# A change to a kernel

A Trainium2 kernel in raw Bass. Each change is traced through the code before it is run; then its result is given, and at the end why.

## The inputs

The reference program's inputs, by name, type and shape:

~~~text
L0_attn_x: float32 [1, 4096, 256]
L0_attn_ln_gamma: float32 [256]
L0_attn_ln_beta: float32 [256]
L0_attn_W_up: float32 [256, 256]
L0_attn_b_up: float32 [256]
L0_attn_conv_w: float32 [128, 1, 3]
L0_attn_conv_b: float32 [128]
L0_attn_W_delta: float32 [128, 128]
L0_attn_b_delta: float32 [128]
L0_attn_W_B: float32 [128, 64]
L0_attn_W_C: float32 [128, 64]
L0_attn_A_log: float32 [128, 64]
L0_attn_D: float32 [128]
L0_attn_W_down: float32 [128, 256]
L0_attn_b_down: float32 [256]
L0_ffn_gate: float32 [256, 8]
L0_ffn_experts_w1: float32 [8, 256, 1024]
L0_ffn_experts_w2: float32 [8, 1024, 256]
L0_ffn_experts_w3: float32 [8, 256, 1024]
~~~

## The kernel

This version passes the check below. Parts that the changes do not touch are left out, as marked.

~~~python
from contextlib import ExitStack
import numpy as np
import concourse.bass as bass
from concourse import mybir
P = 128
T, D, E, I, N = 4096, 256, 8, 1024, 64
NT = T // P
CH = 512
NC = T // CH
TC = CH // P
# ... lines 11 to 24 stand in the diff
TR = 4
H_RING, P_RING, B_RING, D_RING = 8, 8, 2, 4
EARLY_SETS, SETS = 3, 7
YH_RING = 6
EPS = 1e-5
F32, F32R, I32, U32 = mybir.dt.float32, mybir.dt.float32r, mybir.dt.int32, mybir.dt.uint32
# ... lines 31 to 54 stand in the diff
            for h in range(2):
# ... lines 56 to 63 stand in the diff
    by_pair[PAIR_COUNT] = [("down", NC - 1, 0), ("down", NC - 1, 1)]
# ... lines 65 to 71 stand in the diff
    work = [[] for _ in range(PAIR_COUNT)]
# ... lines 73 to 79 stand in the diff
                      dvec, w_dn, b_dn, gate, w_all, c_ident, c_upper, c_pick, c_win, c_first,
                      c_start, c_token, out):
    with ExitStack() as ctx:
        def sb(name, shape, dt=F32):
            return ctx.enter_context(nc.sbuf_tensor(name, shape, dt))
# ... lines 85 to 91 stand in the diff
        b_rep = sb("b_rep", [P, T])
        c_rep = sb("c_rep", [P, NC, CH + 2])
        spare = sb("spare", [P, 7, CH])
        wring = sb("wring", [P, KS, WROW])
        arena = sb("arena", [P, 24 * CH])
        stack = sb("stack", [P, 2, 2, CH], F32R)
        pick = sb("pick", [P, 2 * QUADS, P], F32R)
        sr = sb("sr", [P, 2, CH])
# ... lines 100 to 119 stand in the diff
        wbc = sb("wbc", [P, 2, P])
        wdn = sb("wdn", [P, D])
        vec = sb("vec", [P, 12])
        half = sb("half", [P, 5])
# ... lines 124 to 128 left out
        row_i = sb("row_i", [P, TILES], I32)
        new_i = sb("new_i", [P, TILES], I32)
# ... lines 131 to 133 left out
        ones, first, start, token = (hid[:, 3, a:b] for a, b in ((0, P), (P, P + E), (P + E, P + E + TILES),
                                                                 (P + E + TILES, P + E + TILES + NT)))
        gsb = hid[:, 3, 2 * P - 2 * E:2 * P].rearrange("p (h e) -> p h e", h=2)
        w_in = ue[:, :, 0:P]
# ... lines 138 to 144 stand in the diff
        stat = ring[:, 14, 0:6 * NT].rearrange("p (n k) -> p n k", k=6)
        mv = ring[:, 14, 192:192 + 2 * NT].rearrange("p (n k) -> p n k", k=2)
        rs, ve, root, ve2, root2 = (ring[:, 14, 256 + NT * k:256 + NT * (k + 1)] for k in range(5))
        def small(k, n=NT * E):
            return ring[:, 16 + k // 2, (k % 2) * 256:(k % 2) * 256 + n]
        def columns(b):
# ... lines 151 to 157 stand in the diff
            return range(EARLY + 2 * s, min(EARLY + 2 * s + 2, BATCHES))
        def stage(name):
            return spare[:, dict(thl=0, hi=0, thr=1, du=1, u=2, cv=3, ex=3, ln=4, lo=4, dlt=5, wm=6)[name], :]
        def of_chunk(rep, c, at):
            return rep[:, :, :].rearrange("p c t -> p (c t)")[:, c * (CH + 2) + at:c * (CH + 2) + at + CH]
# ... lines 163 to 180 left out
        banks = [ctx.enter_context(nc.psum_tensor(f"bank{i}", [P, 512], F32)) for i in range(8)]
        a_bank, du_bank, y_bank = banks[0:2], banks[2:4], banks[4]
        gu_bank, o_bank = banks[5:7], banks[7]
        def last_bank(c, h):
            return banks[2 * (c % 2) + h]
        def bank_of(turn):
            return gu_bank[NUMBER[turn] % 2]
        def product_bank(c, kind):
            return bank_of((kind, c, 0)) if c else banks[dict(conv=3, delta=0, b=1, c=2)[kind]]
        s_x = [sem(f"s_x{i}") for i in range(4)]
        s_first, s_cst, s_ones, s_mask, s_pick, s_xst = (sem(k) for k in ("s_first", "s_cst", "s_ones", "s_mask", "s_pick", "s_xst"))
        s_setup, s_aneg, s_norm1, s_yh, s_stat, s_root = (sem(k) for k in ("s_setup", "s_aneg", "s_norm1", "s_yh", "s_stat", "s_root"))
        s_xtr, s_xev, s_ytr, s_yev = (sem(k) for k in ("s_xtr", "s_xev", "s_ytr", "s_yev"))
# ... lines 194 to 200 stand in the diff
        s_dl = [sem(f"s_dl{i}") for i in range(D_RING)]
        s_sel, s_exp, s_bm, s_scan = (sem(k) for k in ("s_sel", "s_exp", "s_bm", "s_scan"))
        s_carry, s_hc, s_red, s_gated = (sem(k) for k in ("s_carry", "s_hc", "s_red", "s_gated"))
        s_dn, s_add, s_bias = (sem(k) for k in ("s_dn", "s_add", "s_bias"))
        s_w = [sem(f"s_w{i}") for i in range(KS)]
        s_xg, s_tr = sem("s_xg"), sem("s_tr")
        s_gu, s_xgT, s_th, s_gt, s_ue, s_hid = (sem(k) for k in ("s_gu", "s_xgT", "s_th", "s_gt", "s_ue", "s_hid"))
        s_o, s_oev = sem("s_o"), sem("s_oev")
        s_res = sem("s_res")
        s_ld = [sem(f"s_ld{k}") for k in range(NC)]
        s_again = sem("s_again")
        s_st = [sem(f"s_st{k}") for k in range(4)]
        s_f, s_tf, s_mix, s_fin = (sem(k) for k in ("s_f", "s_tf", "s_mix", "s_fin"))
        CONSTS = 19
        KD, KS_P = 5, 6
        STORES = 16 * 3
        def ge(eng, s, n):
            if n > 0:
                eng.wait_ge(s, n)
        block = ctx.enter_context(nc.Block())
        @block.sync
        def _(sp):
            sp.dma_start(ident[:, :], c_ident).then_inc(s_first, 16)
            sp.dma_start(gsb[:, :, :], gate.rearrange("(h p) e -> p h e", p=P)).then_inc(s_first, 16)
            sp.dma_start(token[:, :], c_token).then_inc(s_first, 16)
# ... lines 226 to 228 left out
            for dst, src in ((cpick, c_pick), (upper, c_upper), (win[:, :], c_win.rearrange("(c n) w -> n c w", c=2)),
# ... lines 230 to 236 left out
                sp.dma_start(dst, src).then_inc(s_cst, 16)
            for q in range(4):
                sp.wait_ge(s_norm1, 2 * q + 2)
                sp.dma_start(xn_d[1024 * q:1024 * q + 1024, :].rearrange("(n p) c -> p n c", p=P),
                             xn[:, 8 * q:8 * q + 8, :]).then_inc(s_xst, 16)
            def store_parts(c):
                sp.wait_ge(s_dlt, (c + 1) * KD)
                sp.dma_start(delta_d[:, cols(c)], stage("dlt")).then_inc(s_partd, 16)
                for n, name in enumerate(("hi", "lo")):
                    sp.dma_start(parts_d[n, :, cols(c)], stage(name)).then_inc(s_partd, 16)
            def load_stack(c):
                sp.wait_ge(s_partd, STORES * (c + 1))
                ge(sp, s_sel, PAIRS * (c - 1))
# ... lines 250 to 266 stand in the diff
                    sp.dma_start(result_rows(c, m),
                                 results[m * T + c * CH:m * T + (c + 1) * CH, :].rearrange("(n p) c -> p n c", p=P)
                                 ).then_inc(s_ld[c], 16)
            store_parts(0)
            load_stack(0)
            for s in range(PAIR_COUNT):
                c, at = s // PAIRS, s % PAIRS
                for name, cc, r in WORK[s]:
                    if name == "store":
                        store_parts(cc)
                    elif name == "stack":
                        load_stack(cc)
# ... lines 279 to 291 stand in the diff
                    sp.wait_ge(s_bm, (NC - 1) * PAIRS)
                    sp.wait_ge(s_hc, (NC - 1) * PAIRS)
                    sp.wait_ge(s_partd, STORES * NC)
                    sp.wait_ge(s_red, QUADS * (NC - 1) + 1)
                    for c in range(NC):
                        sp.dma_start(x_again[c], x[0, cols(c), :].rearrange("(n p) c -> p n c", p=P)).then_inc(s_again, 16)
            sp.wait_ge(s_gated, NC)
            sp.wait_ge(s_carry, NC * QUADS)
            for c in range(EARLY_SETS, SETS):
                load_results(c)
            for c in range(NC):
                sp.wait_ge(s_fin, 2 * c + 2)
                sp.dma_start(out[0, cols(c), :].rearrange("(n p) c -> p n c", p=P), out_rows(c)).then_inc(s_st[c % 4], 16)
                if c + SETS < NC:
                    load_results(c + SETS)
            for k in range(4):
                sp.wait_ge(s_st[k], 16 * NC // 4)
        @block.gpsimd
        def _(pool):
            pool.wait_ge(s_mask, 2)
            pool.wait_ge(s_cst, 16 * CONSTS)
            chosen = cpick.rearrange("p (a c) -> p a c", c=2).unsqueeze(2).broadcast_to([P, QUADS, N, 2])
            for part in range(2):
                ins = pool.tensor_scalar(pick[:, part * QUADS:(part + 1) * QUADS, :].rearrange("p a (n c) -> p a n c", c=2),
                                         chosen, mask[:, part:part + 1], None, ALU.mult)
# ... lines 317 to 333 stand in the diff
                    pool.wait_ge(s_bcev, 2 * c + 2)
                pool.wait_ge(s_scan, s + 1)
                ge(pool, s_red, (s - P_RING) // 4 + 1)
                pool.tensor_tensor(p_ring[:, s % P_RING, :], h_ring[:, s % H_RING, :], of_chunk(c_rep, c, 2),
                                   ALU.mult).then_inc(s_hc, 1)
            def bias_rows(c):
# ... lines 340 to 359 stand in the diff
                    if turn == "rows" and i + 1 < TILES:
                        gather_rows(i + 1)
                    elif turn == "step":
                        hidden(i, k)
            def silu_of_left(c):
                pool.wait_ge(s_sig, c + 1)
                if c:
                    pool.wait_ge(s_red, QUADS * (c - 1) + 1)
                pool.tensor_tensor(stage("u"), stage("thl"), stage("cv"), ALU.mult).then_inc(s_u, 1)
            def gate_of_right(c):
                pool.wait_ge(s_sig, c + 1)
                ge(pool, s_dn, 2 * (c - 1))
                pool.tensor_tensor(sr[:, c % 2, :], stage("thr"), b_rep[:, cols(c)], ALU.mult).then_inc(s_sr, 1)
            def delta_sum(c, part):
                base = KD * c
                if part == 0:
                    pool.wait_ge(s_sp, KS_P * c + 5)
                    pool.tensor_tensor(stage("dlt"), stage("dlt"), stage("ln"), ALU.add).then_inc(s_dlt, 1)
                elif part == 1:
                    pool.wait_ge(s_sp, KS_P * c + 6)
                    pool.tensor_tensor(stage("wm"), stage("wm"), stage("ex"), ALU.subtract).then_inc(s_dlt, 1)
                elif part == 2:
                    pool.wait_ge(s_dlt, base + 2)
                    pool.tensor_tensor(stage("dlt"), stage("dlt"), stage("wm"), ALU.subtract).then_inc(s_dlt, 1)
                else:
                    pool.wait_ge(s_dlt, base + 3)
                    pool.wait_ge(s_u, c + 1)
                    pool.tensor_tensor(stage("du"), stage("dlt"), stage("u"), ALU.mult).then_inc(s_dlt, 1)
            def low_part(c):
                pool.wait_ge(s_hi, c + 1)
                pool.tensor_tensor(stage("lo").bitcast(F32R), stage("du"), stage("hi"), ALU.subtract).then_inc(s_dlt, 1)
# ... lines 391 to 398 left out
            for s in range(PAIR_COUNT):
# ... lines 400 to 410 left out
                for name, c, r in WORK[s]:
# ... lines 412 to 416 left out
                        delta_sum(c, r)
                    elif name == "low":
                        low_part(c)
# ... lines 420 to 425 stand in the diff
        @block.scalar
        def _(act):
            for q in range(4):
# ... lines 429 to 457 left out
            def evict_halves(c):
                left, right = (banks[2], banks[3]) if c == 0 else (o_bank, gu_bank[0])
                act.wait_ge(s_lr, c + 1)
                act.activation(c_rep[:, c, 2:CH + 2], left[:, :], ACT.Identity, bias=vec[:, 4:5])
                if c < NC - 1:
                    act.activation(c_rep[:, c + 1, 0:2], left[:, CH - 2:CH], ACT.Identity, bias=vec[:, 4:5])
# ... lines 464 to 470 stand in the diff
                act.activation(stage("thl"), stage("cv"), ACT.Tanh)
                act.activation(stage("thr"), b_rep[:, cols(c)], ACT.Tanh).then_inc(s_tanh, 1)
            def sigmoids(c):
                act.wait_ge(s_tanh, c + 1)
                act.activation(stage("thl"), stage("thl"), ACT.Identity, bias=1.0)
                act.activation(stage("thr"), stage("thr"), ACT.Identity, bias=1.0).then_inc(s_sig, 1)
            def softplus(c, part):
                if part == 0:
                    act.wait_ge(s_dp, c + 1)
                    act.activation(stage("ex"), product_bank(c, "delta")[:, :], ACT.Abs, bias=vec[:, 10:11]).then_inc(s_sp, 1)
                    act.activation(stage("dlt"), product_bank(c, "delta")[:, :], ACT.Relu, bias=vec[:, 10:11]).then_inc(s_sp, 1)
                elif part == 1:
                    act.wait_ge(s_sp, KS_P * c + 1)
                    act.activation(stage("ex"), stage("ex"), ACT.Exp, scale=-1.0).then_inc(s_sp, 1)
                elif part == 2:
                    act.wait_ge(s_sp, KS_P * c + 3)
                    act.activation(stage("wm"), stage("ex"), ACT.Identity, bias=1.0).then_inc(s_sp, 1)
                    act.activation(stage("ln"), stage("ex"), ACT.Ln, bias=1.0).then_inc(s_sp, 1)
                else:
                    act.wait_ge(s_sp, KS_P * c + 4)
                    act.activation(stage("wm"), stage("wm"), ACT.Identity, bias=-1.0).then_inc(s_sp, 1)
            def high_part(c):
                act.wait_ge(s_dlt, KD * c + 4)
                act.activation(stage("hi").bitcast(F32R), stage("du"), ACT.Copy).then_inc(s_hi, 1)
            def evict_b(c):
                act.wait_ge(s_bc, 2 * c + 1)
                act.wait_ge(s_sr, c + 1)
                act.activation(b_rep[:, cols(c)], product_bank(c, "b")[:, :], ACT.Copy).then_inc(s_bcev, 1)
            def evict_c(c):
                act.wait_ge(s_bc, 2 * c + 2)
                act.activation(of_chunk(c_rep, c, 2), product_bank(c, "c")[:, :], ACT.Copy).then_inc(s_bcev, 1)
            def load_delta(s):
                c, ch = s // PAIRS, 32 * (s % 4) + 2 * ((s % PAIRS) // 4)
                if s % PAIRS == 0:
                    act.wait_ge(s_partd, STORES * (c + 1))
                ge(act, s_exp, s - D_RING + 1)
                act.dma_start(dl_ring[:, s % D_RING, :], delta_d[ch:ch + 2, cols(c)].unsqueeze(0).broadcast_to([N, 2, CH])
# ... lines 508 to 531 stand in the diff
                act.activation(carry[:, 4 * k:4 * k + 4], h_ring[:, r:r + 4, CH - 1], ACT.Copy).then_inc(s_carry, 1)
            def turns(here):
# ... lines 534 to 541 stand in the diff
                        evict_b(i)
                    elif turn == "c":
                        evict_c(i)
                    elif turn == "step":
# ... lines 546 to 552 stand in the diff
            evict_columns(0)
            evict_halves(0)
            scale_rows(2)
# ... lines 556 to 577 left out
            for s in range(PAIR_COUNT):
# ... lines 579 to 582 left out
                act.activation(a_bank[s % 2][:, :], dl_ring[:, s % D_RING, :], ACT.Exp,
                               scale=a_neg[:, s % PAIRS:s % PAIRS + 1]).then_inc(s_exp, 1)
# ... lines 585 to 596 left out
                        high_part(c)
                if s % 4 == 1 and s >= 5:
                    save_carry((s - 5) // 4)
# ... lines 600 to 605 stand in the diff
                act.wait_ge(s_f, c + 1)
                ge(act, s_fin, 2 * (c - 1))
                for h in range(2):
                    act.activation(last_bank(c, h)[:, :].rearrange("p (n c) -> p n c", c=D),
                                   half_rows(result_rows(c, 0), h), ACT.Tanh, scale=0.5).then_inc(s_tf, 1)
        @block.vector
        def _(v):
# ... lines 613 to 619 left out
            v.tensor_reduce(quarter[:, :], ident[:, :].rearrange("p (r k) -> p r k", k=32), AX.X, ALU.max).then_inc(s_mask, 1)
# ... lines 621 to 651 left out
            v.tensor_tensor(mask[:, :], quarter[:, 0:2], quarter[:, 2:4], ALU.add).then_inc(s_mask, 1)
# ... lines 653 to 657 left out
            v.tensor_scalar(half[:, 4:5], vec[:, 5:6], 0.5, None, ALU.mult).then_inc(s_setup, 1)
# ... lines 659 to 665 left out
            v.tensor_scalar(a_neg[:, :], a_neg[:, :], -1.0, None, ALU.mult).then_inc(s_setup, 1)
# ... lines 667 to 678 left out
            apart, ratio = small(3, NT), small(4, NT)
# ... lines 680 to 690 left out
            v.tensor_tensor(apart, m2, m1, ALU.subtract).then_inc(s_rex, 1)
            v.tensor_tensor(msk.rearrange("p (e n) -> p n e", n=NT), ne(hot1), ne(hot2), ALU.add).then_inc(s_cnt, 1)
# ... lines 693 to 696 left out
            v.wait_ge(s_cnt, 2)
            v.wait_ge(s_ones, 1)
            link(v.tensor_tensor_scan(out=incl, data0=small(11), data1=banks[7][:, 256:512], initial=0.0,
# ... lines 700 to 706 stand in the diff
            link(v.tensor_scalar(pad, need, float(SLOT), None, ALU.mult))
            link(v.tensor_tensor_scan(out=ends, data0=ones[:, 0:E], data1=pad, initial=0.0, op0=ALU.mult, op1=ALU.add))
            link(v.tensor_tensor(shift, ends, pad, ALU.subtract))
# ... lines 710 to 718 stand in the diff
            whole = ring[:, 17, 320:320 + 2 * NT].rearrange("p (k n) -> p k n", k=2).bitcast(U32)
            link(v.tensor_copy(whole, slot_hi))
            link(v.tensor_scalar(whole, whole, P - 1, None, ALU.bitwise_and))
# ... lines 722 to 728 left out
            for k in range(2):
                ins = v.tensor_scalar(goal[:, k, :], token[:, :], float(k * T + 1), None, ALU.add)
            ins.then_inc(s_slot, 1)
# ... lines 732 to 748 stand in the diff
                                       op0=ALU.add, op1=ALU.add).then_inc(s_placed, 1)
                v.wait_ge(s_placed, 3)
                v.tensor_copy(dest[:, :], place[:, :]).then_inc(s_placed, 1)
                v.wait_ge(s_placed, 4)
# ... lines 753 to 760 stand in the diff
            link(v.tensor_scalar(new, te2, float(E), None, ALU.is_lt))
            link(v.tensor_copy(live_i[:, :], new))
            link(v.tensor_scalar(te2, te2, float(E - 1), float(KS), ALU.min, ALU.mult))
# ... lines 764 to 766 left out
            v.tensor_copy(new_i[:, :], new).then_inc(s_table, 1)
            v.wait_ge(s_table, 1)
            def mult(s):
# ... lines 770 to 774 left out
                v.tensor_tensor(b_ring[:, s % B_RING, :], du_bank[s % 2][:, :], b_rep[:, cols(c)], ALU.mult).then_inc(s_bm, 1)
            def scan(s):
# ... lines 777 to 779 left out
                ge(v, s_hc, s - H_RING + 1)
                ge(v, s_carry, (s - H_RING) // 4 + 1)
                v.tensor_tensor_scan(out=h_ring[:, s % H_RING, :], data0=a_bank[s % 2][:, :],
# ... lines 783 to 800 stand in the diff
                rows = xn[:, c * TC + 2 * h:c * TC + 2 * h + 2, 0:D]
                v.tensor_tensor(rows, rows, bank_of(("down", c, h))[:, :].rearrange("p (n c) -> p n c", c=D), ALU.add
                                ).then_inc(s_add, 1)
            for s in range(PAIR_COUNT):
# ... lines 805 to 812 left out
                c, at = s // PAIRS, s % PAIRS
                if c and at == 5:
                    gate_chunk(c - 1)
                if s:
# ... lines 817 to 822 stand in the diff
            def mix(c):
                chain = [last_bank(c, h)[:, :].rearrange("p (n c) -> p n c", c=D) for h in range(2)]
                v.wait_ge(s_add, 2 * c + 2)
                ge(v, s_st[c % 4], 16 * (c // 4))
                for h in range(2):
                    v.wait_ge(s_tf, 2 * c + h + 1)
                    v.scalar_tensor_tensor(out=chain[h], in0=chain[h], scalar=1.0, in1=half_rows(result_rows(c, 0), h),
                                           op0=ALU.add, op1=ALU.mult).then_inc(s_mix, 1)
                for h in range(2):
                    v.wait_ge(s_mix, 4 * c + h + 1)
                    v.scalar_tensor_tensor(out=chain[h], in0=chain[h], scalar=0.5,
                                           in1=half_rows(xn[:, c * TC:(c + 1) * TC, :], h),
                                           op0=ALU.mult, op1=ALU.mult).then_inc(s_mix, 1)
                for h in range(2):
                    v.wait_ge(s_mix, 4 * c + h + 3)
                    v.tensor_tensor(half_rows(out_rows(c), h), chain[h], half_rows(x_again[c], h), ALU.add).then_inc(s_fin, 1)
# ... lines 839 to 845 left out
        def _(pe):
# ... lines 847 to 866 left out
            def transpose_y(c):
# ... lines 868 to 872 left out
                else:
                    pe.wait_ge(s_lrev, c)
# ... lines 875 to 885 left out
            def product(c, kind):
                if kind == "conv":
                    pe.wait_ge(s_lrev, c + 1)
# ... lines 889 to 891 left out
                    ins.then_inc(s_cv, 1)
                    return
                if kind == "delta":
                    pe.wait_ge(s_u, c + 1)
                w = wdl[:, :] if kind == "delta" else wbc[:, "bc".index(kind), :]
                pe.matmul(product_bank(c, kind)[:, :], w, stage("u"), start=True, stop=True).then_inc(s_dp if kind == "delta" else s_bc, 1)
# ... lines 898 to 906 left out
            pe.wait_ge(s_lrev, 1)
            for kind in ("conv", "delta", "b", "c"):
                product(0, kind)
            def place_batch(b):
# ... lines 911 to 917 stand in the diff
            for b in range(EARLY):
                place_batch(b)
            pe.wait_ge(s_pick, 1)
            pe.wait_ge(s_table, 1)
            live = {}
            def if_live(tile, products, bank, done):
# ... lines 924 to 930 left out
                with pe.Else():
                    pe.matmul(bank[:, 0:2], ident[:, :], ident[:, 0:2], start=True, stop=True).then_inc(done, 1)
            def reduce_quad(q):
# ... lines 934 to 937 left out
                if i == 0:
                    ge(pe, s_gated, q // QUADS)
                    pe.wait_ge(s_u, q // QUADS + 1)
                    pe.matmul(y_bank[:, :], taps[:, 3, :], stage("u"), start=True, stop=False, skip_group_check=True)
                for g in range(4):
                    ins = pe.matmul(y_bank[32 * g:32 * g + 32, :], win[:, 30 - 2 * i:62 - 2 * i],
                                    p_ring[:, (4 * q + g) % P_RING, :], start=False, stop=(i == QUADS - 1),
                                    skip_group_check=True)
                ins.then_inc(s_red, 1)
            def down(c, h):
                pe.wait_ge(s_gated, c + 1)
                for n in range(2):
                    ins = pe.matmul(bank_of(("down", c, h))[:, n * D:(n + 1) * D], sr[:, c % 2, (2 * h + n) * P:(2 * h + n + 1) * P],
# ... lines 951 to 987 stand in the diff
                c, g, i16 = s // PAIRS, s % 4, (s % PAIRS) // 4
                if s % PAIRS == 0:
                    pe.wait_ge(s_stack[c % 2], 32 * (c // 2 + 1))
# ... lines 991 to 994 left out
            def bank_free(n):
                if n < 2:
                    pe.wait_ge(s_lrev, NC)
# ... lines 998 to 1010 stand in the diff
                    pe.wait_ge(s_bcev, 2 * t + 1 + "bc".index(kind))
            def turns(here):
# ... lines 1013 to 1019 stand in the diff
                        transpose_rows(t)
                    elif kind == "step":
                        gate_and_up(t, k)
# ... lines 1023 to 1041 left out
def kernel(**inputs):
# ... lines 1043 to 1045 left out
    at, ff = "L0_attn_", "L0_ffn_"
# ... lines 1047 to 1051 left out
    arrays = dict(
# ... lines 1053 to 1058 left out
        w_all=np.concatenate([np.stack([w1, w3], 3).reshape(E * KS, P, 4 * P),
# ... lines 1060 to 1073 left out
~~~

## The check

Each version is built for the chip and then run in the instruction-level simulator with its race detector on. The run must end, and the outputs must be finite and agree with the reference within bounds. A version can fail by a data race, a semaphore race, a deadlock, NaN or inf, wrong values, a read of memory that it has not written, or a refusal by the build. The simulator fills memory that was never written with NaN and refuses most reads of bytes that still belong to an earlier tile. The race detector takes semaphore waits and drains, with what follows from them, as order. Queue order serves between TensorE's matmuls and transposes, except in the row-tile case below; on another engine it does not order a compute instruction's write after an earlier compute instruction's read, whatever the distance. It also counts as data races, when nothing orders them, two engines on one PSUM bank and 32-partition quadrant, reads included; two matmuls from different row tiles of one tiling mode into one bank and quadrant; and two Pool instructions in which different Q7 cores both read or both write the same 16 partitions, the cores being counted from each operand's start partition. A wait on an engine's compute instruction covers its earlier compute instructions. Most reads of SBUF or PSUM bytes last written under another tensor's name are refused, padding included.

## Change 1, to the kernel above

~~~diff
--- before.py
+++ after.py
@@ -11,14 +11,14 @@
 PAIRS = P // 2
 QUADS = PAIRS // 4
 PAIR_COUNT = NC * PAIRS
-SLOT = 256
-SH = SLOT // P
+SLOT = P
 FULL = 2 * T // SLOT
 TILES = FULL + E - 1
 KS = I // P
+STEPS = KS // 2
+SW = 2 * SLOT
 WROW = 2 * 2 * P + D
 BLOCKS = 2 * NT
-HALVES = TILES * SH
 BATCH = 4
 BATCHES = BLOCKS // BATCH
 EARLY = 8
@@ -31,24 +31,29 @@
 ALU, ACT, AX = mybir.AluOpType, mybir.ActivationFunctionType, mybir.AxisListType
 MOE_FIRST = 16
 PLACED_AT = 6
-TILE_PAIRS = 12
-WORK_AFTER = dict(tanh=("conv", 1), sigmoid=("conv", 2), silu=("conv", 3), right=("conv", 4), exp=("delta", 2), ln=("delta", 3),
+LONG_TILES = 67
+LONG, SHORT = 7, 5
+STEP_PAIR, OUT_PAIR, ROWS_PAIR = ((0, 2, 4, 5), (0, 1, 2, 3)), ((3, 6, 8, 8), (4, 4, 6, 6)), (6, 2)
+LOAD_OF = dict(step=4, out=2, rows=1, down=2, delta=2, b=2, c=2)
+WORK_AFTER = dict(conv=("pairs", 14), tanh=("pairs", 17), sigmoid=("pairs", 18), silu=("pairs", 19), right=("pairs", 20),
+                  exp=("delta", 2), ln=("delta", 3),
                   less=("delta", 4), sum=("delta", 5), round=("delta", 10), low=("delta", 11), store=("delta", 13),
                   stack=("delta", 17))
-WORK_PARTS = dict(sum=4)
+WORK_PARTS = dict(sum=4, conv=3)
 BIAS_AT = 61
 def turns_by_pair():
     by_pair = [[] for _ in range(PAIR_COUNT + 1)]
     by_pair[MOE_FIRST - 1].append(("rows", 0, 0))
     for i in range(TILES):
-        first = MOE_FIRST + TILE_PAIRS * i
-        for k in range(KS):
-            by_pair[first + 3 * (k // 2) + k % 2].append(("step", i, k))
-            by_pair[first + 3 * (k // 2) + 5].append(("out", i, k))
+        first = MOE_FIRST + LONG * min(i, LONG_TILES) + SHORT * max(i - LONG_TILES, 0)
+        form = int(i >= LONG_TILES)
         if i + 1 < TILES:
-            by_pair[first + 8].append(("rows", i + 1, 0))
+            by_pair[first + ROWS_PAIR[form]].append(("rows", i + 1, 0))
+        for j in range(STEPS):
+            by_pair[first + STEP_PAIR[form][j]].append(("step", i, j))
+            by_pair[first + OUT_PAIR[form][j]].append(("out", i, j))
     def next_free(s):
-        return next(p for p in range(s, PAIR_COUNT) if all(kind == "out" for kind, i, k in by_pair[p]))
+        return next(p for p in range(s, PAIR_COUNT) if sum(LOAD_OF[kind] for kind, i, j in by_pair[p]) <= 2)
     for c in range(NC):
         if c > 0:
             at = PAIRS * c + 6
@@ -56,8 +61,8 @@
                 at = next_free(at)
                 by_pair[at].append(("down", c - 1, h))
         if c + 1 < NC:
-            at = PAIRS * c + 14
-            for kind, apart in (("conv", 6), ("delta", 3), ("b", 3), ("c", 0)):
+            at = PAIRS * c + 21
+            for kind, apart in (("delta", 3), ("b", 3), ("c", 0)):
                 at = next_free(at)
                 by_pair[at].append((kind, c + 1, 0))
                 at += apart
@@ -65,7 +70,7 @@
     return by_pair
 BY_PAIR = turns_by_pair()
 PAIR_OF = {t: s for s, here in enumerate(BY_PAIR) for t in here}
-RESULTS_AT = min(PAIR_OF[("out", TILES - 1, KS - 1)] + 8, PAIR_COUNT - 1)
+RESULTS_AT = min(PAIR_OF[("out", TILES - 1, STEPS - 1)] + 8, PAIR_COUNT - 1)
 TURNS = [t for here in BY_PAIR for t in here if t[0] != "out"]
 NUMBER = {t: i for i, t in enumerate(TURNS)}
 def work_by_pair():
@@ -73,7 +78,8 @@
     for c in range(1, NC):
         for name, (kind, after) in WORK_AFTER.items():
             for r in range(WORK_PARTS.get(name, 1)):
-                work[PAIR_OF[(kind, c, 0)] + after + r].append((name, c, r))
+                first = PAIRS * (c - 1) if kind == "pairs" else PAIR_OF[(kind, c, 0)]
+                work[first + after + r].append((name, c, r))
     return work
 WORK = work_by_pair()
 def mamba_and_experts(nc, x, gam, bet, w_up, b_up, conv_w, conv_b, w_dl, b_dl, w_b2, w_c2, a_log,
@@ -85,7 +91,7 @@
         def sem(name):
             return ctx.enter_context(nc.semaphore(name))
         xn_d = nc.dram_tensor("xn_d", [T, D], F32).ap()
-        results = nc.dram_tensor("results", [2 * T + HALVES * P, D], F32).ap()
+        results = nc.dram_tensor("results", [2 * T + TILES * P, D], F32).ap()
         delta_d = nc.dram_tensor("delta_d", [P, T], F32).ap()
         parts_d = nc.dram_tensor("parts_d", [2, P, T], F32).ap()
         xn = sb("xn", [P, NT, D])
@@ -100,20 +106,20 @@
         taps = sb("taps", [P, 4, P])
         carry = sb("carry", [P, PAIRS])
         a_neg = sb("a_neg", [P, PAIRS])
-        xg = sb("xg", [P, SH, D])
-        dest = sb("dest", [P, HALVES], U32)
-        source = sb("source", [P, HALVES], U32)
-        weight = sb("weight", [P, HALVES])
-        place = sb("place", [P, HALVES])
+        xg = sb("xg", [P, 2, D])
+        dest = sb("dest", [P, TILES], U32)
+        source = sb("source", [P, TILES], U32)
+        weight = sb("weight", [P, TILES])
+        place = sb("place", [P, TILES])
         iota = sb("iota", [P, P])
-        halves = sb("halves", [P, HALVES])
+        tiles = sb("tiles", [P, TILES])
         beyond = sb("beyond", [P, 1])
-        xgT = sb("xgT", [P, 2, 2, SLOT])
-        o_sb = sb("o_sb", [P, SH, D])
-        th = sb("th", [P, SLOT])
-        gt = sb("gt", [P, 2, SLOT])
-        ue = sb("ue", [P, 2, SLOT])
-        hid = sb("hid", [P, 4, SLOT])
+        xgT = sb("xgT", [P, 4, 2, SLOT])
+        o_sb = sb("o_sb", [P, 2, D])
+        th = sb("th", [P, SW])
+        gt = sb("gt", [P, 2, SW])
+        ue = sb("ue", [P, 2, SW])
+        hid = sb("hid", [P, 4, SW])
         ident = sb("ident", [P, P])
         win = sb("win", [P, 62])
         wdl = sb("wdl", [P, P])
@@ -138,7 +144,7 @@
         yh = wring[:, :, :].rearrange("p k c -> p (k c)").rearrange("p (n c) -> p n c", c=D)
         prob, slot_hi, slot_lo, goal = (route[:, 2 * k:2 * k + 2, :] for k in range(4))
         ring = arena[:, :].rearrange("p (r t) -> p r t", t=CH)
-        colsT = (xgT[:, :, :, :].rearrange("p a h t -> p a (h t)"), ring[:, 22:24, :])
+        colsT = (xgT[:, :, :, :].rearrange("p (x a) h t -> p x (a h t)", x=2), ring[:, 22:24, :])
         h_ring, p_ring = ring[:, 0:H_RING, :], ring[:, H_RING:H_RING + P_RING, :]
         b_ring = ring[:, H_RING + P_RING:H_RING + P_RING + B_RING, :]
         dl_ring = ring[:, H_RING + P_RING + B_RING:H_RING + P_RING + B_RING + D_RING, :]
@@ -151,7 +157,7 @@
             return (xg, o_sb)[b % 2][:, :, :].rearrange("p s c -> p (s c)").rearrange("p (n c) -> p n c", c=P)
         def hots(b):
             home = b_rep[:, T - 2 * CH * (1 + b % 2):T - 2 * CH * (b % 2)]
-            return home[:, 0:BATCH * 2 * HALVES].rearrange("p (n a h) -> p n a h", n=BATCH, a=2)
+            return home[:, 0:BATCH * 2 * TILES].rearrange("p (n a h) -> p n a h", n=BATCH, a=2)
         def blocks(rep, b):
             return rep[:, b // (NT // BATCH), (b * BATCH) % NT:(b * BATCH) % NT + BATCH]
         def batches_at(s):
@@ -194,7 +200,7 @@
         s_lr, s_lrev, s_logit = (sem(k) for k in ("s_lr", "s_lrev", "s_logit"))
         s_rt, s_rex, s_rex2, s_cnt, s_slot, s_table = (sem(k) for k in ("s_rt", "s_rex", "s_rex2", "s_cnt", "s_slot", "s_table"))
         s_val, s_hot, s_perm, s_placed = (sem(k) for k in ("s_val", "s_hot", "s_perm", "s_placed"))
-        s_cv, s_cvs, s_tanh, s_sig, s_u, s_sr = (sem(k) for k in ("s_cv", "s_cvs", "s_tanh", "s_sig", "s_u", "s_sr"))
+        s_cv, s_cvs, s_taps, s_tanh, s_sig, s_u, s_sr = (sem(k) for k in ("s_cv", "s_cvs", "s_taps", "s_tanh", "s_sig", "s_u", "s_sr"))
         s_dp, s_bc, s_bcev, s_sp, s_dlt, s_hi = (sem(k) for k in ("s_dp", "s_bc", "s_bcev", "s_sp", "s_dlt", "s_hi"))
         s_partd = sem("s_partd")
         s_stack = [sem("s_stack0"), sem("s_stack1")]
@@ -250,17 +256,20 @@
                 for n in range(2):
                     sp.dma_start(stack[64 * n:64 * n + 64, c % 2, :, :].bitcast(F32),
                                  parts_d[n, :, cols(c)].rearrange("(j c) t -> c j t", c=64)).then_inc(s_stack[c % 2], 16)
-            def load_weights(i):
-                row = sp.value_load(row_i[0:1, i:i + 1], min_val=0, max_val=(E - 1) * KS)
-                new = sp.value_load(new_i[0:1, i:i + 1], min_val=0, max_val=1)
-                with sp.If(new > 0):
-                    for k in range(KS):
-                        ge(sp, s_o, KS * (i - 1) + k + 1)
-                        sp.dma_start(wring[:, k, :], w_all[bass.ds(row + k, 1), :, :].rearrange("a p c -> p (a c)")
+            rows_at, is_new = {}, {}
+            def load_weights(i, steps):
+                if i not in rows_at:
+                    rows_at[i] = sp.value_load(row_i[0:1, i:i + 1], min_val=0, max_val=(E - 1) * KS)
+                    is_new[i] = sp.value_load(new_i[0:1, i:i + 1], min_val=0, max_val=1)
+                slots = [2 * j + r for j in steps for r in range(2)]
+                with sp.If(is_new[i] > 0):
+                    for k in slots:
+                        ge(sp, s_o, STEPS * (i - 1) + k // 2 + 1)
+                        sp.dma_start(wring[:, k, :], w_all[bass.ds(rows_at[i] + k, 1), :, :].rearrange("a p c -> p (a c)")
                                      ).then_inc(s_w[k], 16)
                 with sp.Else():
-                    for k in range(KS):
-                        ge(sp, s_o, KS * (i - 1) + k + 1)
+                    for k in slots:
+                        ge(sp, s_o, STEPS * (i - 1) + k // 2 + 1)
                         sp.sem_inc(s_w[k], 16)
             def load_results(c):
                 for m in range(2):
@@ -279,13 +288,13 @@
                 if s == MOE_FIRST - 3:
                     sp.wait_ge(s_ytr, NC)
                     sp.wait_ge(s_table, 1)
-                    load_weights(0)
-                for turn, i, k in BY_PAIR[s]:
-                    if turn == "step" and k == 0 and i:
-                        load_weights(i)
+                    load_weights(0, range(STEPS))
+                for turn, i, j in BY_PAIR[s]:
+                    if turn == "out" and i + 1 < TILES:
+                        load_weights(i + 1, [j])
                 if s == RESULTS_AT:
-                    sp.wait_ge(s_o, KS * TILES)
-                    sp.wait_ge(s_res, 16 * SH * TILES)
+                    sp.wait_ge(s_o, STEPS * TILES)
+                    sp.wait_ge(s_res, 16 * TILES)
                     for c in range(EARLY_SETS):
                         load_results(c)
                 if s == (NC - 1) * PAIRS + 12:
@@ -317,17 +326,15 @@
             ins.then_inc(s_pick, 1)
             def values_of_halves(b):
                 pool.wait_ge(s_hot, 2 * b + 1)
-                shape = [P, BATCH, HALVES]
+                shape = [P, BATCH, TILES]
                 goals, weights = hots(b)[:, :, 0, :], hots(b)[:, :, 1, :]
                 pool.tensor_tensor(goals, weights, blocks(goal, b).unsqueeze(2).broadcast_to(shape), ALU.mult).then_inc(s_val, 1)
                 pool.wait_ge(s_val, 2 * b + 1)
                 pool.tensor_tensor(weights, weights, blocks(prob, b).unsqueeze(2).broadcast_to(shape), ALU.mult).then_inc(s_val, 1)
             def gather_rows(i):
                 ge(pool, s_tr, i)
-                for s in range(SH):
-                    n = SH * i + s
-                    pool.indirect_dma_start(xg[:, s, :], None, xn_d,
-                                            bass.IndirectOffsetOnAxis(source[:, n:n + 1], 0)).then_inc(s_xg, 16)
+                pool.indirect_dma_start(xg[:, i % 2, :], None, xn_d,
+                                        bass.IndirectOffsetOnAxis(source[:, i:i + 1], 0)).then_inc(s_xg, 16)
             def state_by_c(s):
                 c = s // PAIRS
                 if s % PAIRS == 0:
@@ -340,20 +347,19 @@
                 pool.wait_ge(s_xst, 16 * 4)
                 rows = xn[:, c * TC:(c + 1) * TC, 0:D]
                 pool.tensor_tensor(rows, rows, bdn[:, :].unsqueeze(1).broadcast_to([P, TC, D]), ALU.add).then_inc(s_bias, 1)
-            def hidden(i, kk):
-                k = KS * i + kk
+            def hidden(i, j):
+                k = STEPS * i + j
                 pool.wait_ge(s_gt, k + 1)
                 pool.wait_ge(s_ue, k + 1)
                 ge(pool, s_o, k - 3)
                 pool.tensor_tensor(hid[:, k % 4, :], gt[:, k % 2, :], ue[:, k % 2, :], ALU.mult).then_inc(s_hid, 1)
             def scatter_results(i):
                 pool.wait_ge(s_oev, i + 1)
-                for s in range(SH):
-                    pool.indirect_dma_start(results, bass.IndirectOffsetOnAxis(dest[:, SH * i + s:SH * i + s + 1], 0),
-                                            o_sb[:, s, :], None).then_inc(s_res, 16)
+                pool.indirect_dma_start(results, bass.IndirectOffsetOnAxis(dest[:, i:i + 1], 0),
+                                        o_sb[:, i % 2, :], None).then_inc(s_res, 16)
             def after_outs(here):
                 for turn, i, k in here:
-                    if turn == "out" and k == KS - 1:
+                    if turn == "out" and k == STEPS - 1:
                         scatter_results(i)
             def after_turns(here):
                 for turn, i, k in here:
@@ -420,6 +426,8 @@
                 if s % PAIRS == BIAS_AT:
                     bias_rows(s // PAIRS)
             state_by_c(PAIR_COUNT - 1)
+            for here in BY_PAIR[PAIR_COUNT - 2:PAIR_COUNT]:
+                after_outs(here)
             for c in range(NC):
                 pool.wait_ge(s_ld[c], 32)
                 pool.tensor_tensor(result_rows(c, 0), result_rows(c, 0), result_rows(c, 1), ALU.add).then_inc(s_f, 1)
@@ -464,7 +472,6 @@
                 act.activation(b_rep[:, cols(c)], right[:, :], ACT.Identity, bias=half[:, 4:5], scale=0.5).then_inc(s_lrev, 1)
             def evict_conv(c):
                 act.wait_ge(s_cv, c + 1)
-                ge(act, s_partd, STORES * c)
                 act.activation(stage("cv"), product_bank(c, "conv")[:, :], ACT.Identity, bias=half[:, 3:4]).then_inc(s_cvs, 1)
             def tanhs(c):
                 act.wait_ge(s_cvs, c + 1)
@@ -508,24 +515,21 @@
                               ).then_inc(s_dl[s % D_RING], 16)
             def evict_rows(i):
                 act.wait_ge(s_tr, i + 1)
-                act.activation(xgT[:, i % 2, :, :].rearrange("p h t -> p (h t)"), bank_of(("rows", i, 0))[:, :], ACT.Copy
+                act.activation(xgT[:, i % 2, :, :].rearrange("p h t -> p (h t)"), bank_of(("rows", i, 0))[:, 0:SW], ACT.Copy
                                ).then_inc(s_xgT, 1)
-            def tanh_and_up(i, kk):
-                k, bank = KS * i + kk, bank_of(("step", i, kk))
+            def tanh_and_up(i, j):
+                k, bank = STEPS * i + j, bank_of(("step", i, j))
                 act.wait_ge(s_gu, k + 1)
                 ge(act, s_gt, k)
-                act.activation(th[:, :], bank[:, 0:SLOT], ACT.Tanh, scale=0.5).then_inc(s_th, 1)
+                act.activation(th[:, :], bank[:, 0:SW], ACT.Tanh, scale=0.5).then_inc(s_th, 1)
                 ge(act, s_hid, k - 1)
-                act.activation(ue[:, k % 2, :], bank[:, SLOT:2 * SLOT], ACT.Copy).then_inc(s_ue, 1)
+                act.activation(ue[:, k % 2, :], bank[:, SW:2 * SW], ACT.Copy).then_inc(s_ue, 1)
             def evict_out(i):
-                act.wait_ge(s_o, KS * (i + 1))
+                act.wait_ge(s_o, STEPS * (i + 1))
                 if i == 0:
                     act.wait_ge(s_placed, 5)
-                ge(act, s_res, 16 * SH * i)
-                for s in range(SH):
-                    ins = act.activation(o_sb[:, s, :], o_bank[:, s * D:(s + 1) * D], ACT.Identity,
-                                         scale=weight[:, SH * i + s:SH * i + s + 1])
-                ins.then_inc(s_oev, 1)
+                ge(act, s_res, 16 * (i - 1))
+                act.activation(o_sb[:, i % 2, :], o_bank[:, 0:D], ACT.Identity, scale=weight[:, i:i + 1]).then_inc(s_oev, 1)
             def save_carry(q):
                 act.wait_ge(s_scan, 4 * q + 4)
                 r, k = (4 * q) % H_RING, q % QUADS
@@ -534,8 +538,6 @@
                 for turn, i, k in here:
                     if turn == "rows":
                         evict_rows(i)
-                    elif turn == "conv":
-                        evict_conv(i)
                     elif turn == "delta":
                         softplus(i, 0)
                     elif turn == "b":
@@ -546,7 +548,7 @@
                         tanh_and_up(i, k)
             def outs(here):
                 for turn, i, k in here:
-                    if turn == "out" and k == KS - 1:
+                    if turn == "out" and k == STEPS - 1:
                         evict_out(i)
             scale_rows(0)
             scale_rows(1)
@@ -600,6 +602,7 @@
                 if s:
                     outs(BY_PAIR[s - 1])
                 turns(BY_PAIR[s])
+            outs(BY_PAIR[PAIR_COUNT - 1])
             save_carry(PAIR_COUNT // 4 - 1)
             act.wait_ge(s_scan, PAIR_COUNT)
             for c in range(NC):
@@ -700,7 +703,7 @@
                                       op0=ALU.mult, op1=ALU.add))
             link(v.tensor_tensor(excl, incl, banks[7][:, 256:512], ALU.subtract))
             link(v.tensor_tensor(cnt, iv[:, :, NT - 1], xv[:, :, 0], ALU.subtract))
-            te = ring[:, 16, 0:E * TILES].rearrange("p (e t) -> p e t", t=TILES)
+            te = ring[:, 12:14, :].rearrange("p a t -> p (a t)")[:, 0:E * TILES].rearrange("p (e t) -> p e t", t=TILES)
             link(v.tensor_tensor(te, start[:, :].unsqueeze(1).broadcast_to([P, E, TILES]),
                                  cnt.unsqueeze(2).broadcast_to([P, E, TILES]), ALU.is_lt))
             link(v.tensor_reduce(need, te, AX.X, ALU.add))
@@ -710,9 +713,7 @@
             link(v.tensor_tensor(shift, shift, xv[:, :, 0], ALU.subtract))
             link(v.tensor_tensor(slotf, excl, banks[7][:, 0:256], ALU.add))
             link(v.tensor_tensor(sv, sv, shift.unsqueeze(2).broadcast_to([P, E, NT]), ALU.add))
-            for half_tile in range(SH):
-                v.tensor_scalar(halves[:, :].rearrange("p (t h) -> p t h", h=SH)[:, :, half_tile], start[:, :],
-                                float(P * half_tile), None, ALU.add)
+            v.tensor_copy(tiles[:, :], start[:, :])
             for k, hot in enumerate((hot1, hot2)):
                 link(v.tensor_tensor(ne(tmp), ne(hot), slotf.rearrange("p (e n) -> p n e", n=NT), ALU.mult))
                 link(v.tensor_reduce(slot_hi[:, k, :], ne(tmp), AX.X, ALU.add))
@@ -732,17 +733,17 @@
             def one_hots(b):
                 v.wait_ge(s_slot, 1)
                 ge(v, s_perm, b - 1)
-                v.tensor_tensor(hots(b)[:, :, 1, :], blocks(slot_hi, b).unsqueeze(2).broadcast_to([P, BATCH, HALVES]),
-                                halves[:, :].unsqueeze(1).broadcast_to([P, BATCH, HALVES]), ALU.is_equal).then_inc(s_hot, 1)
+                v.tensor_tensor(hots(b)[:, :, 1, :], blocks(slot_hi, b).unsqueeze(2).broadcast_to([P, BATCH, TILES]),
+                                tiles[:, :].unsqueeze(1).broadcast_to([P, BATCH, TILES]), ALU.is_equal).then_inc(s_hot, 1)
                 v.tensor_tensor(columns(b), blocks(slot_lo, b).unsqueeze(2).broadcast_to([P, BATCH, P]),
                                 iota[:, :].unsqueeze(1).broadcast_to([P, BATCH, P]), ALU.is_equal).then_inc(s_hot, 1)
             def placed():
-                goals, weights = y_bank[:, 0:HALVES], y_bank[:, HALVES:2 * HALVES]
+                goals, weights = y_bank[:, 0:TILES], y_bank[:, TILES:2 * TILES]
                 v.wait_ge(s_perm, BATCHES)
                 v.tensor_scalar(place[:, :], goals, 0.5, None, ALU.is_lt).then_inc(s_placed, 1)
                 v.tensor_copy(weight[:, :], weights)
                 v.wait_ge(s_placed, 1)
-                v.scalar_tensor_tensor(out=place[:, :], in0=halves[:, :], scalar=beyond[:, :], in1=place[:, :],
+                v.scalar_tensor_tensor(out=place[:, :], in0=tiles[:, :], scalar=beyond[:, :], in1=place[:, :],
                                        op0=ALU.add, op1=ALU.mult).then_inc(s_placed, 1)
                 v.wait_ge(s_placed, 2)
                 v.scalar_tensor_tensor(out=place[:, :], in0=goals, scalar=-1.0, in1=place[:, :],
@@ -753,8 +754,8 @@
                 v.tensor_scalar(source[:, :], dest[:, :], T - 1, None, ALU.bitwise_and).then_inc(s_placed, 1)
             for b in range(EARLY):
                 one_hots(b)
-            tl = ring[:, 16, 0:TILES * E].rearrange("p (t e) -> p t e", e=E)
-            te2, new = ring[:, 16, 400:400 + TILES], ring[:, 16, 450:450 + TILES]
+            tl = ring[:, 12:14, :].rearrange("p a t -> p (a t)")[:, 0:TILES * E].rearrange("p (t e) -> p t e", e=E)
+            te2, new = ring[:, 15, 0:TILES], ring[:, 15, P:P + TILES]
             link(v.tensor_tensor(tl, start[:, :].unsqueeze(2).broadcast_to([P, TILES, E]),
                                  ends.unsqueeze(1).broadcast_to([P, TILES, E]), ALU.is_ge))
             link(v.tensor_reduce(te2, tl, AX.X, ALU.add))
@@ -783,18 +784,28 @@
                                      data1=b_ring[:, s % B_RING, :], initial=carry[:, q:q + 1],
                                      op0=ALU.mult, op1=ALU.add).then_inc(s_scan, 1)
             def gates(here):
-                for turn, i, kk in here:
+                for turn, i, j in here:
                     if turn == "step":
-                        k = KS * i + kk
+                        k = STEPS * i + j
                         v.wait_ge(s_th, k + 1)
                         v.wait_ge(s_ue, k + 1)
                         ge(v, s_hid, k - 1)
                         v.scalar_tensor_tensor(out=gt[:, k % 2, :], in0=th[:, :], scalar=1.0,
-                                               in1=bank_of((turn, i, kk))[:, 0:SLOT], op0=ALU.add, op1=ALU.mult).then_inc(s_gt, 1)
+                                               in1=bank_of((turn, i, j))[:, 0:SW], op0=ALU.add, op1=ALU.mult).then_inc(s_gt, 1)
             def gate_chunk(c):
                 v.wait_ge(s_red, QUADS * (c + 1))
                 v.wait_ge(s_sr, c + 1)
                 v.tensor_tensor(sr[:, c % 2, :], y_bank[:, :], sr[:, c % 2, :], ALU.mult).then_inc(s_gated, 1)
+            def conv(c, tap):
+                cv = stage("cv")
+                if tap == 0:
+                    v.wait_ge(s_partd, STORES * c)
+                    v.wait_ge(s_lrev, c + 1)
+                    v.tensor_scalar(cv, of_chunk(c_rep, c, 2), half[:, 2:3], half[:, 3:4], ALU.mult, ALU.add).then_inc(s_taps, 1)
+                else:
+                    v.wait_ge(s_taps, 2 * (c - 1) + tap)
+                    v.scalar_tensor_tensor(out=cv, in0=of_chunk(c_rep, c, 2 - tap), scalar=half[:, 2 - tap:3 - tap],
+                                           in1=cv, op0=ALU.mult, op1=ALU.add).then_inc(s_taps if tap == 1 else s_cvs, 1)
             def add_rows(c, h):
                 v.wait_ge(s_dn, 2 * c + h + 1)
                 v.wait_ge(s_bias, c + 1)
@@ -817,6 +828,9 @@
                     for turn, t, h in BY_PAIR[s - 1]:
                         if turn == "down":
                             add_rows(t, h)
+                for name, t, r in WORK[s]:
+                    if name == "conv":
+                        conv(t, r)
             scan(PAIR_COUNT - 1)
             gates(BY_PAIR[PAIR_COUNT - 1])
             gate_chunk(NC - 1)
@@ -911,7 +925,7 @@
                 pe.wait_ge(s_hot, 2 * b + 2)
                 pe.wait_ge(s_val, 2 * b + 2)
                 for n in range(BATCH):
-                    ins = pe.matmul(y_bank[:, 0:2 * HALVES], columns(b)[:, n, :],
+                    ins = pe.matmul(y_bank[:, 0:2 * TILES], columns(b)[:, n, :],
                                     hots(b)[:, n, :, :].rearrange("p a h -> p (a h)"),
                                     start=(b == 0 and n == 0), stop=(b == BATCHES - 1 and n == BATCH - 1))
                 ins.then_inc(s_perm, 1)
@@ -951,37 +965,37 @@
                                     wdn[:, :], start=True, stop=True)
                 ins.then_inc(s_dn, 1)
             def expert_out(k):
-                i, r = k // KS, k % KS
+                i, r = k // STEPS, k % STEPS
                 pe.wait_ge(s_hid, k + 1)
                 if r == 0:
                     ge(pe, s_oev, i)
                 def products():
-                    for s in range(SH):
-                        ins = pe.matmul(o_bank[:, s * D:(s + 1) * D], hid[:, k % 4, s * P:(s + 1) * P],
-                                        wring[:, r, 4 * P:WROW], start=(r == 0 and s == 0), stop=(r == KS - 1),
-                                        skip_group_check=True)
+                    for m in range(2):
+                        ins = pe.matmul(o_bank[:, 0:D], hid[:, k % 4, m * SLOT:(m + 1) * SLOT], wring[:, 2 * r + m, 4 * P:WROW],
+                                        start=(r == 0 and m == 0), stop=(r == STEPS - 1 and m == 1), skip_group_check=True)
                     return ins
                 if_live(i, products, o_bank, s_o)
             def transpose_rows(i):
                 bank = bank_of(("rows", i, 0))
-                pe.wait_ge(s_xg, 32 * (i + 1))
+                pe.wait_ge(s_xg, 16 * (i + 1))
                 def products():
                     for h in range(2):
-                        for s in range(SH):
-                            ins = pe.transpose(bank[:, h * SLOT + s * P:h * SLOT + (s + 1) * P],
-                                               xg[:, s, h * P:(h + 1) * P], ident[:, :])
+                        ins = pe.transpose(bank[:, h * SLOT:(h + 1) * SLOT], xg[:, i % 2, h * P:(h + 1) * P], ident[:, :])
                     return ins
                 if_live(i, products, bank, s_tr)
-            def gate_and_up(i, kk):
-                bank = bank_of(("step", i, kk))
-                if kk == 0:
+            def gate_and_up(i, j):
+                bank = bank_of(("step", i, j))
+                if j == 0:
                     pe.wait_ge(s_xgT, i + 1)
-                pe.wait_ge(s_w[kk], 16 * (i + 1))
+                for k in (2 * j, 2 * j + 1):
+                    pe.wait_ge(s_w[k], 16 * (i + 1))
                 def products():
-                    for m in range(2):
-                        for h in range(2):
-                            ins = pe.matmul(bank[:, m * SLOT:(m + 1) * SLOT], wring[:, kk, (2 * m + h) * P:(2 * m + h + 1) * P],
-                                            xgT[:, i % 2, h, :], start=(h == 0), stop=(h == 1))
+                    for r in range(2):
+                        for m in range(2):
+                            for h in range(2):
+                                ins = pe.matmul(bank[:, m * SW + r * SLOT:m * SW + (r + 1) * SLOT],
+                                                wring[:, 2 * j + r, (2 * m + h) * P:(2 * m + h + 1) * P],
+                                                xgT[:, i % 2, h, :], start=(h == 0), stop=(h == 1))
                     return ins
                 if_live(i, products, bank, s_gu)
             def spread(s):
@@ -998,13 +1012,11 @@
                     return
                 kind, t, k = TURNS[n - 2]
                 if kind == "step":
-                    pe.wait_ge(s_gt, KS * t + k + 1)
+                    pe.wait_ge(s_gt, STEPS * t + k + 1)
                 elif kind == "rows":
                     pe.wait_ge(s_xgT, t + 1)
                 elif kind == "down":
                     pe.wait_ge(s_add, 2 * t + k + 1)
-                elif kind == "conv":
-                    pe.wait_ge(s_cvs, t + 1)
                 elif kind == "delta":
                     pe.wait_ge(s_sp, KS_P * t + 2)
                 else:
@@ -1013,7 +1025,7 @@
                 for turn in here:
                     kind, t, k = turn
                     if kind == "out":
-                        expert_out(KS * t + k)
+                        expert_out(STEPS * t + k)
                         continue
                     bank_free(NUMBER[turn])
                     if kind == "rows":
~~~

### Trace

1. Hunks in order.
- Constants: SLOT 256→128, so FULL=64, TILES=71, STEPS=4, SW=256; SH and HALVES go.
- Schedule: 7 or 5 pairs per tile, new LOAD_OF; conv leaves the turns and becomes work at pairs 14 to 16 of each chunk.
- Buffers: `results`, xg, dest, source, weight, place, `tiles`, xgT, o_sb, th, gt, ue, hid; views colsT, hots. New s_taps.
- SP: weights load two slots at each out; s_res total 16*TILES.
- Pool: one gather, one scatter per tile, slots i%2; an after_outs tail.
- ACT: evict_rows, tanh_and_up, evict_out on o_sb[:, i%2] with a new s_res count; conv eviction leaves the loop.
- DVE: te, tl, te2, new move to ring rows 12, 13, 15; conv in three taps.
- PE: place_batch, expert_out, transpose_rows, gate_and_up, bank_free re-indexed.

2. Schedule ends. Tile 0 starts at pair 16. Tile 70 starts at 16+7*67+5*3=500, with steps at 500 to 503 and outs at 504, 504, 506, 506. RESULTS_AT=min(514, 511)=511. All turns fit, and the tails that call outs for 510 and 511 meet no out.

3. Weight slots. A load for tile i+1, step j waits `s_o` ≥ 4i+j+1, issued at the pair of out (i,j). In the long form the outs are at +3, +6, +8, +8, and the next tile's steps are at +7, +9, +11, +12, always later. At the change of form, tile 66 (first 478) has outs at 481, 484, 486, 486, and tile 67 steps run at 485 to 488. In the short form outs are at +4, +4, +6, +6 and next steps at +5 to +8. PE never reaches a step before the out its load needs. No cycle. Each `s_w[k]` has one increment of 16 outstanding, because the next needs the out that follows `pe.wait_ge(s_w[k], 16 * (i + 1))`.

4. Sizes. The constants in hid row 3 end at 128+8+71+32=239, below gsb at 2P-2E=240. hots needs 4*2*71=568 of 1024. te needs 8*71=568, more than one 512-column row, hence two rows. y_bank uses 142 columns. The largest dump row is 2T+71*128-1, inside `results`. The xg, o_sb and xgT sizes are unchanged. colsT gives x=2 rows of 512. These close.

5. Moved tables. te and tl sit in p_ring rows 4 and 5; te2 and new in row 7. Pool writes p_ring only after `pool.wait_ge(s_scan, s + 1)`, and DVE issues scans after the table work, with a wait on s_table between. Whether earlier setup holds something live there lies in left-out lines.

6. Conv by taps. Chunk 1: tap 0 waits s_partd ≥ 48 and s_lrev ≥ 2; s_taps reaches 1, then 2; tap 2 raises s_cvs. The next chunk waits s_taps ≥ 3 and 4, matching `2 * (c - 1) + tap`. Does cv overwrite a live ex, both index 3? The stores of chunk c-1 follow all five s_dlt increments, which follow the reads of ex and of cv. tanhs waits s_cvs, so the removed ACT wait on s_partd is still implied. Is c_rep read before evict_c overwrites it? Product c follows s_u, s_sig, s_tanh, s_cvs. Closed. The operands are SBUF tensors with [P,1] scalars, legal on VectorE. What half[:, 0:3] holds is set in left-out lines.

7. Timing of chunk work. Conv is at 14 to 16, tanh 17, sigmoid 18, silu 19, right 20, delta from 21. next_free admits load ≤2; in the long form pair +3 (one out, load 2) qualifies, so a place is found about every 7 pairs. Delta by about 27, and stack 17 later, is within 64. No stall shows.

8. Banks. A step fills columns 0:256 (gate) and 256:512 (up); each accumulation group closes before the next start. expert_out starts only at r=0, m=0 and accumulates eight matmuls over 0:256. bank_free follows the consumer: s_gt ≥ 4t+k+1. Conv is no longer in TURNS, so its removed branch is unused. hid keeps four slots with `ge(pool, s_o, k - 3)`: hidden(1,0), k=4, waits out 0. Good.

9. Gathers. gather_rows(i) waits s_tr ≥ i, so transpose i-1 has run, which itself waited s_xg ≥ 16*i. At most one gather is outstanding on s_xg. The exact count is unambiguous.

10. Scatters. The lines are `ge(act, s_res, 16 * (i - 1))` before writing o_sb[:, i % 2], `pool.wait_ge(s_oev, i + 1)` before scatter i, and `.then_inc(s_res, 16)`. Tile 0: no wait, slot 0. Tile 1: wait of 0, slot 1. Tile 2: wait s_res ≥ 16, slot 0, meant to say scatter 0 has finished reading. What else may have raised s_res? Scatter 1 needs only s_oev ≥ 2, from evict_out(1), which waited for nothing on s_res. So scatters 0 and 1 can both be in flight.

11. Does anything finish scatter 0 before scatter 1 starts? Pool's wait is on s_oev only. The gathers between them wait s_tr, a PE event, which does not wait on s_res. PE's out of tile 1 waits `s_oev, i`, meaning the eviction, not the scatter. SP waits s_res only at pair 511. Nothing does. The order of two DMAs on Pool's queue is not enough: the Trainium skill's DMA page says completions are not ordered, that a DMA's 16 comes from engines finishing independently, and that two DMAs in flight on one semaphore can fill the count early, so each in-flight slot needs its own.

12. Last trip. Tile 70 waits 16*69 while scatters 68 and 69 may both be outstanding. The old count `16 * SH * i` was the total of everything issued, so no mixture could meet it early. The other two-deep uses here have a semaphore per slot: s_dl[s % D_RING], s_stack[c % 2], s_st[c % 4]. s_res has one. The same hole would let evict_out(70) write slot 0 while scatter 68 reads it, a data hazard that follows from the ambiguous wait.

13. Remaining. `sp.wait_ge(s_res, 16 * TILES)` is the full total and sound. evict_out for a dead tile reads o_bank data left finite by earlier tiles. rows_at and is_new hold registers from the first out of a tile to its last; the register budget is not shown.

14. Forecast. The arithmetic, rings and conv chain hold in the printed lines. The certain structural fault is evict_out's wait on s_res, which increments of two unordered scatters can meet. The check counts that as a semaphore race. The data race on o_sb is its consequence and ranks second.

Verdict before the run: it fails with a semaphore race (chance of passing: 14 in 100).

### Result

The version failed with a semaphore race.

~~~text
SemaphoreRace: Activation (I-16410) waits for semaphore $182 s_res >= 1072, which can be met by Pool (I-11436) (incremented it to 1072) and also by Pool (I-11475) (incremented it to 1088): on hardware the wait may pass after either.
~~~

## Trying a fix

Steps 10 to 12 found this fault. In `evict_out`, the message's 1072 is 16 * (68 - 1), so i is 68; Pool's 1072 is scatter 66 and its 1088 is scatter 67. Each `o_sb` slot needs its own count, which SP's final wait must then follow.

~~~diff
--- before.py
+++ after.py
@@ -213,5 +213,5 @@
         s_gu, s_xgT, s_th, s_gt, s_ue, s_hid = (sem(k) for k in ("s_gu", "s_xgT", "s_th", "s_gt", "s_ue", "s_hid"))
         s_o, s_oev = sem("s_o"), sem("s_oev")
-        s_res = sem("s_res")
+        s_res = [sem(f"s_res{i}") for i in range(2)]
         s_ld = [sem(f"s_ld{k}") for k in range(NC)]
         s_again = sem("s_again")
@@ -295,5 +295,6 @@
                 if s == RESULTS_AT:
                     sp.wait_ge(s_o, STEPS * TILES)
-                    sp.wait_ge(s_res, 16 * TILES)
+                    for k in range(2):
+                        sp.wait_ge(s_res[k], 16 * ((TILES + 1 - k) // 2))
                     for c in range(EARLY_SETS):
                         load_results(c)
@@ -357,5 +358,5 @@
                 pool.wait_ge(s_oev, i + 1)
                 pool.indirect_dma_start(results, bass.IndirectOffsetOnAxis(dest[:, i:i + 1], 0),
-                                        o_sb[:, i % 2, :], None).then_inc(s_res, 16)
+                                        o_sb[:, i % 2, :], None).then_inc(s_res[i % 2], 16)
             def after_outs(here):
                 for turn, i, k in here:
@@ -529,5 +530,5 @@
                 if i == 0:
                     act.wait_ge(s_placed, 5)
-                ge(act, s_res, 16 * (i - 1))
+                ge(act, s_res[i % 2], 16 * (i // 2))
                 act.activation(o_sb[:, i % 2, :], o_bank[:, 0:D], ACT.Identity, scale=weight[:, i:i + 1]).then_inc(s_oev, 1)
             def save_carry(q):
~~~

Before `evict_out(i)`, slot i % 2 has had exactly i // 2 scatters, and its next one follows this eviction through `s_oev`, so the wait is unambiguous and the slot is free. SP waits for 36 and 35 scatters, 71 together. One semaphore is added. The remaining risk is a fault that the stop hid, such as one in the moved tables, or a left-out use of `s_res`; the printed waits otherwise hold. Chance of passing: 77 in 100.

The patched version passed the check.

The run confirms that one semaphore per `o_sb` slot removes the reported race and shows no second fault. It does not explain why the message named tile 68 first, and the patched version was not run on a chip. The patch cures the fault and adds no more order than the two slots need: a scatter may still overlap the next eviction. It gives up no part of the change. No other printed place needs the same mend.

## Why change 1 failed

For a wait for at least a count, an increment that it did not count is safe when it is ordered after the wait, or after the increments that the wait counted. The later scatter here is ordered after neither. The Trainium skill's page "DMA: Bandwidth & Descriptors" asks for one semaphore per in-flight slot. Before the change, the next scatter needed the eviction behind `16 * SH * i`, so it came after the wait.

A chip could be harmed: ScalarE could overwrite `o_sb` rows that an unfinished scatter still reads.

The trace in hindsight. Step 10 decided it, and steps 11 and 12 confirmed it. Step 12 is false in "The other two-deep uses here have a semaphore per slot: s_dl[s % D_RING], s_stack[c % 2], s_st[c % 4]": `D_RING` is 4 and `s_st` has four semaphores; only `s_stack` is two-deep. The message names only tile 68 and shows no reason for that tile. The data hazard on `o_sb` in steps 12 and 14 is absent from the patched version, whose wait covers every earlier scatter from the same slot. Steps 5 and 6 left setup and `half` to unprinted lines, and step 13 left the register budget; the patched version's result settles these for the check.

To carry over. When a buffer that DMAs use gets more slots and its wait no longer counts every DMA issued on the semaphore, look at each DMA that the wait does not count. It is safe when it is ordered after the wait, or after the completion of the DMAs that the wait counts. If it is ordered after neither, and nothing else shows the waiting engine that the counted DMAs are complete, the count no longer says which DMA finished.
